# Order of the weight preparation around the first token group of the four-layer fused kernel

A Trainium2 kernel in Tile, reviewed for correctness before it was run.

## The reference

~~~python
import numpy as np
import jax
import jax.numpy as jnp
def _softmax(x, axis=-1):
    return jax.nn.softmax(x, axis=axis)
def _gelu(x):
    return jax.nn.gelu(x, approximate=True)
def _silu(x):
    return jax.nn.silu(x)
def _sigmoid(x):
    return jax.nn.sigmoid(x)
def _layernorm(x, axis=-1, eps=1e-05):
    m = jnp.mean(x, axis=axis, keepdims=True)
    v = jnp.var(x, axis=axis, keepdims=True)
    return (x - m) / jnp.sqrt(v + eps)
def _scatter_add(tgt, idx, src, axis=0):
    return tgt.at[idx].add(src)
def _segment_sum(src, seg, n):
    return jax.ops.segment_sum(src, seg, n)
kernel_name = 'mk_seq_postln_d2_jaxref_r4_9bc4da'
def setup_inputs(seed: int=0):
    np.random.seed(seed)
    _w = jnp.asarray
    def _L0_attn_setup():
        import jax, jax.numpy as jnp
        import numpy as np
        BLOCK_H = 32
        BLOCK_W = 32
        N_FEAT = 1024
        K_FEAT = 1024
        key = jax.random.key(seed)
        k1, k2, k3 = jax.random.split(key, 3)
        data = jax.random.normal(k1, (4, 256, K_FEAT), dtype=jnp.float32)
        weight = jax.random.normal(k2, (N_FEAT, K_FEAT), dtype=jnp.float32) * 0.02
        nb, kb = (N_FEAT // BLOCK_H, K_FEAT // BLOCK_W)
        block_pattern = jax.random.randint(k3, (nb, kb), 0, 2, dtype=jnp.int32)
        mask = jnp.repeat(jnp.repeat(block_pattern, BLOCK_H, axis=0), BLOCK_W, axis=1)
        return {'data': data, 'weight': weight, 'mask': mask}
    _L0_attn_in = _L0_attn_setup()
    def _L0_ffn_setup():
        import jax, jax.numpy as jnp
        import numpy as np
        LORA_RANK = 16
        LORA_ALPHA = 16
        LORA_SCALE = LORA_ALPHA / LORA_RANK
        key = jax.random.key(seed)
        k1, k2, k3, k4, k5 = jax.random.split(key, 5)
        B, S, D_IN, D_OUT, N_LORA, R = (8, 512, 1024, 1024, 3, LORA_RANK)
        std = 1.0 / np.sqrt(D_IN)
        x = jax.random.normal(k1, (B, S, D_IN), dtype=jnp.float32)
        weight = jax.random.truncated_normal(k2, -3.0, 3.0, (D_OUT, D_IN), dtype=jnp.float32) * std
        bias = jax.random.normal(k3, (D_OUT,), dtype=jnp.float32) * 0.01
        lora_A = jax.random.normal(k4, (N_LORA, R, D_IN), dtype=jnp.float32) * std
        lora_B = jax.random.normal(k5, (N_LORA, D_OUT, R), dtype=jnp.float32) * 0.02
        lora_start_indices = jnp.arange(4, dtype=jnp.int64) * 2
        return {'x': x, 'weight': weight, 'bias': bias, 'lora_A': lora_A, 'lora_B': lora_B, 'lora_start_indices': lora_start_indices}
    _L0_ffn_in = _L0_ffn_setup()
    def _L1_attn_setup():
        import jax, jax.numpy as jnp
        import numpy as np
        DEPTH, DIM, DFF, VOCAB = (4, 128, 512, 1024)
        EPS = 1e-05
        def layernorm(x, w, b):
            mu = jnp.mean(x, axis=-1, keepdims=True)
            var = jnp.mean((x - mu) ** 2, axis=-1, keepdims=True)
            return (x - mu) * jax.lax.rsqrt(var + EPS) * w + b
        def sconv(x, phazor_c, last_conv_c):
            B, L, D = x.shape
            r = jnp.abs(phazor_c)
            p = jnp.tanh(r) * jnp.exp(1j * jnp.angle(phazor_c))
            prog = p[None, :] ** jnp.arange(L, dtype=jnp.float32)[:, None]
            filt_fft = jnp.fft.fft(prog, n=2 * L, axis=0)
            x_fft = jnp.fft.fft(x.astype(jnp.complex64), n=2 * L, axis=1)
            conv = jnp.fft.ifft(filt_fft[None] * x_fft, axis=1)[:, :L]
            conv = conv + last_conv_c[None, None, :] * prog[None] * p[None, None, :]
            return conv.real.astype(x.dtype)
        def _forward(x, Win, bin, ln1_w, ln1_b, phz_re, phz_im, lc_re, lc_im, sc_lin, ln2_w, ln2_b, W1, b1, W2, b2, lnl_w, lnl_b, Wout, bout):
            h = jnp.einsum('blv,dv->bld', x, Win) + bin
            def body(h, p):
                l1w, l1b, pr, pi, lr, li, scl, l2w, l2b, w1, b1_, w2, b2_ = p
                y = jax.nn.silu(layernorm(h, l1w, l1b))
                y = sconv(y, pr + 1j * pi, lr + 1j * li)
                h = h + y * scl
                y = layernorm(h, l2w, l2b)
                y = jax.nn.silu(jnp.einsum('bld,fd->blf', y, w1) + b1_)
                y = jnp.einsum('blf,df->bld', y, w2) + b2_
                return (h + y, None)
            xs = (ln1_w, ln1_b, phz_re, phz_im, lc_re, lc_im, sc_lin, ln2_w, ln2_b, W1, b1, W2, b2)
            h, _ = jax.lax.scan(body, h, xs)
            h = layernorm(h, lnl_w, lnl_b)
            return jnp.einsum('bld,vd->blv', h, Wout) + bout
        key = jax.random.key(seed)
        ks = jax.random.split(key, 20)
        f32 = jnp.float32
        inp = {}
        inp['x'] = jax.random.normal(ks[0], (2, 1024, VOCAB), dtype=f32)
        inp['Win'] = jax.random.normal(ks[1], (DIM, VOCAB), dtype=f32) * VOCAB ** (-0.5)
        inp['bin'] = jnp.zeros((DIM,), f32)
        inp['ln1_w'] = jnp.ones((DEPTH, DIM), f32)
        inp['ln1_b'] = jnp.zeros((DEPTH, DIM), f32)
        ang = 2 * np.pi * jnp.arange(DIM, dtype=f32) / DIM
        mag = jnp.abs(jax.random.normal(ks[2], (DEPTH, DIM), dtype=f32))
        inp['phz_re'] = mag * jnp.cos(ang)[None]
        inp['phz_im'] = mag * jnp.sin(ang)[None]
        inp['lc_re'] = jax.random.normal(ks[3], (DEPTH, DIM), dtype=f32)
        inp['lc_im'] = jax.random.normal(ks[4], (DEPTH, DIM), dtype=f32)
        inp['sc_lin'] = jnp.ones((DEPTH, DIM), f32)
        inp['ln2_w'] = jnp.ones((DEPTH, DIM), f32)
        inp['ln2_b'] = jnp.zeros((DEPTH, DIM), f32)
        inp['W1'] = jax.random.normal(ks[5], (DEPTH, DFF, DIM), dtype=f32) * DIM ** (-0.5)
        inp['b1'] = jnp.zeros((DEPTH, DFF), f32)
        inp['W2'] = jax.random.normal(ks[6], (DEPTH, DIM, DFF), dtype=f32) * DFF ** (-0.5)
        inp['b2'] = jnp.zeros((DEPTH, DIM), f32)
        inp['lnl_w'] = jnp.ones((DIM,), f32)
        inp['lnl_b'] = jnp.zeros((DIM,), f32)
        inp['Wout'] = jax.random.normal(ks[7], (VOCAB, DIM), dtype=f32) * DIM ** (-0.5)
        inp['bout'] = jnp.zeros((VOCAB,), f32)
        return inp
    _L1_attn_in = _L1_attn_setup()
    def _L1_ffn_setup():
        import jax, jax.numpy as jnp
        import numpy as np
        IMAGE_START_POS = 34
        Q_START = IMAGE_START_POS + 144 + 1
        Q_END = -1
        LORA_ALPHA = 32
        LORA_RANK = 16
        SCALING = LORA_ALPHA / LORA_RANK
        key = jax.random.key(seed)
        ks = jax.random.split(key, 7)
        B_, S, D, O, E, R = (4, 512, 1024, 1024, 8, LORA_RANK)
        s = 0.02
        return {'x': jax.random.normal(ks[0], (B_, S, D), jnp.float32), 'W': jax.random.normal(ks[1], (O, D), jnp.float32) * s, 'b': jax.random.normal(ks[2], (O,), jnp.float32) * s, 'A': jax.random.normal(ks[3], (E, R, D), jnp.float32) * s, 'B': jax.random.normal(ks[4], (E, O, R), jnp.float32) * s, 'router_W': jax.random.normal(ks[5], (E, D), jnp.float32) * s, 'router_b': jax.random.normal(ks[6], (E,), jnp.float32) * s}
    _L1_ffn_in = _L1_ffn_setup()
    _d = {'L0_attn_data': _L0_attn_in['data'], 'L0_attn_weight': _L0_attn_in['weight'], 'L0_attn_mask': _L0_attn_in['mask'], 'L0_ffn_weight': _L0_ffn_in['weight'], 'L0_ffn_bias': _L0_ffn_in['bias'], 'L0_ffn_lora_A': _L0_ffn_in['lora_A'], 'L0_ffn_lora_B': _L0_ffn_in['lora_B'], 'L0_ffn_lora_start_indices': _L0_ffn_in['lora_start_indices'], 'L1_attn_Win': _L1_attn_in['Win'], 'L1_attn_bin': _L1_attn_in['bin'], 'L1_attn_ln1_w': _L1_attn_in['ln1_w'], 'L1_attn_ln1_b': _L1_attn_in['ln1_b'], 'L1_attn_phz_re': _L1_attn_in['phz_re'], 'L1_attn_phz_im': _L1_attn_in['phz_im'], 'L1_attn_lc_re': _L1_attn_in['lc_re'], 'L1_attn_lc_im': _L1_attn_in['lc_im'], 'L1_attn_sc_lin': _L1_attn_in['sc_lin'], 'L1_attn_ln2_w': _L1_attn_in['ln2_w'], 'L1_attn_ln2_b': _L1_attn_in['ln2_b'], 'L1_attn_W1': _L1_attn_in['W1'], 'L1_attn_b1': _L1_attn_in['b1'], 'L1_attn_W2': _L1_attn_in['W2'], 'L1_attn_b2': _L1_attn_in['b2'], 'L1_attn_lnl_w': _L1_attn_in['lnl_w'], 'L1_attn_lnl_b': _L1_attn_in['lnl_b'], 'L1_attn_Wout': _L1_attn_in['Wout'], 'L1_attn_bout': _L1_attn_in['bout'], 'L1_ffn_W': _L1_ffn_in['W'], 'L1_ffn_b': _L1_ffn_in['b'], 'L1_ffn_A': _L1_ffn_in['A'], 'L1_ffn_B': _L1_ffn_in['B'], 'L1_ffn_router_W': _L1_ffn_in['router_W'], 'L1_ffn_router_b': _L1_ffn_in['router_b']}
    _x0 = _d['L0_attn_data']
    _d['L0_attn_data'] = jax.random.normal(jax.random.fold_in(jax.random.key(seed), 1), (4, 1024, 1024), dtype=_x0.dtype)
    del _x0
    return _d
def reference(L0_attn_data, L0_attn_weight, L0_attn_mask, L0_ffn_weight, L0_ffn_bias, L0_ffn_lora_A, L0_ffn_lora_B, L0_ffn_lora_start_indices, L1_attn_Win, L1_attn_bin, L1_attn_ln1_w, L1_attn_ln1_b, L1_attn_phz_re, L1_attn_phz_im, L1_attn_lc_re, L1_attn_lc_im, L1_attn_sc_lin, L1_attn_ln2_w, L1_attn_ln2_b, L1_attn_W1, L1_attn_b1, L1_attn_W2, L1_attn_b2, L1_attn_lnl_w, L1_attn_lnl_b, L1_attn_Wout, L1_attn_bout, L1_ffn_W, L1_ffn_b, L1_ffn_A, L1_ffn_B, L1_ffn_router_W, L1_ffn_router_b):
    def _L0_attn_ref(data, weight, mask):
        import jax, jax.numpy as jnp
        import numpy as np
        BLOCK_H = 32
        BLOCK_W = 32
        N_FEAT = 1024
        K_FEAT = 1024
        N, K = weight.shape
        nb, kb = (N // BLOCK_H, K // BLOCK_W)
        block_mask = mask.reshape(nb, BLOCK_H, kb, BLOCK_W).astype(jnp.float32).sum(axis=(1, 3)) > 0
        elem_mask = jnp.repeat(jnp.repeat(block_mask, BLOCK_H, axis=0), BLOCK_W, axis=1)
        w_masked = weight * elem_mask.astype(weight.dtype)
        out = jnp.einsum('bsk,nk->bsn', data, w_masked)
        return out
    def _L0_ffn_ref(x, weight, bias, lora_A, lora_B, lora_start_indices):
        import jax, jax.numpy as jnp
        import numpy as np
        LORA_RANK = 16
        LORA_ALPHA = 16
        LORA_SCALE = LORA_ALPHA / LORA_RANK
        y = jnp.einsum('bsd,od->bso', x, weight) + bias
        B = x.shape[0]
        seg = jnp.searchsorted(lora_start_indices, jnp.arange(B), side='right') - 1
        adapter_idx = jnp.clip(seg - 1, 0, lora_A.shape[0] - 1)
        A = lora_A[adapter_idx]
        Bw = lora_B[adapter_idx]
        lo = jnp.einsum('bsr,bor->bso', jnp.einsum('bsd,brd->bsr', x, A), Bw) * LORA_SCALE
        use_lora = (seg > 0)[:, None, None]
        return y + jnp.where(use_lora, lo, jnp.zeros((), dtype=y.dtype))
    def _L1_attn_ref(x, Win, bin, ln1_w, ln1_b, phz_re, phz_im, lc_re, lc_im, sc_lin, ln2_w, ln2_b, W1, b1, W2, b2, lnl_w, lnl_b, Wout, bout):
        import jax, jax.numpy as jnp
        import numpy as np
        DEPTH, DIM, DFF, VOCAB = (4, 128, 512, 1024)
        EPS = 1e-05
        def layernorm(x, w, b):
            mu = jnp.mean(x, axis=-1, keepdims=True)
            var = jnp.mean((x - mu) ** 2, axis=-1, keepdims=True)
            return (x - mu) * jax.lax.rsqrt(var + EPS) * w + b
        def sconv(x, phazor_c, last_conv_c):
            B, L, D = x.shape
            r = jnp.abs(phazor_c)
            p = jnp.tanh(r) * jnp.exp(1j * jnp.angle(phazor_c))
            prog = p[None, :] ** jnp.arange(L, dtype=jnp.float32)[:, None]
            filt_fft = jnp.fft.fft(prog, n=2 * L, axis=0)
            x_fft = jnp.fft.fft(x.astype(jnp.complex64), n=2 * L, axis=1)
            conv = jnp.fft.ifft(filt_fft[None] * x_fft, axis=1)[:, :L]
            conv = conv + last_conv_c[None, None, :] * prog[None] * p[None, None, :]
            return conv.real.astype(x.dtype)
        def _forward(x, Win, bin, ln1_w, ln1_b, phz_re, phz_im, lc_re, lc_im, sc_lin, ln2_w, ln2_b, W1, b1, W2, b2, lnl_w, lnl_b, Wout, bout):
            h = jnp.einsum('blv,dv->bld', x, Win) + bin
            def body(h, p):
                l1w, l1b, pr, pi, lr, li, scl, l2w, l2b, w1, b1_, w2, b2_ = p
                y = jax.nn.silu(layernorm(h, l1w, l1b))
                y = sconv(y, pr + 1j * pi, lr + 1j * li)
                h = h + y * scl
                y = layernorm(h, l2w, l2b)
                y = jax.nn.silu(jnp.einsum('bld,fd->blf', y, w1) + b1_)
                y = jnp.einsum('blf,df->bld', y, w2) + b2_
                return (h + y, None)
            xs = (ln1_w, ln1_b, phz_re, phz_im, lc_re, lc_im, sc_lin, ln2_w, ln2_b, W1, b1, W2, b2)
            h, _ = jax.lax.scan(body, h, xs)
            h = layernorm(h, lnl_w, lnl_b)
            return jnp.einsum('bld,vd->blv', h, Wout) + bout
        return _forward(x, Win, bin, ln1_w, ln1_b, phz_re, phz_im, lc_re, lc_im, sc_lin, ln2_w, ln2_b, W1, b1, W2, b2, lnl_w, lnl_b, Wout, bout)
    def _L1_ffn_ref(x, W, b, A, B, router_W, router_b):
        import jax, jax.numpy as jnp
        import numpy as np
        IMAGE_START_POS = 34
        Q_START = IMAGE_START_POS + 144 + 1
        Q_END = -1
        LORA_ALPHA = 32
        LORA_RANK = 16
        SCALING = LORA_ALPHA / LORA_RANK
        x_q = x[:, Q_START:Q_END, :]
        q = x_q.mean(axis=1)
        logits = q @ router_W.T + router_b
        routing = jax.nn.softmax(logits, axis=-1)
        base = x @ W.T + b
        t = jnp.einsum('bsd,erd->bser', x, A)
        lora = jnp.einsum('bser,eor,be->bso', t, B, routing) * SCALING
        return base + lora
    x = L0_attn_data
    x = _layernorm(x + _L0_attn_ref(x, L0_attn_weight, L0_attn_mask), axis=-1)
    x = _layernorm(x + _L0_ffn_ref(x, L0_ffn_weight, L0_ffn_bias, L0_ffn_lora_A, L0_ffn_lora_B, L0_ffn_lora_start_indices), axis=-1)
    x = _layernorm(x + _L1_attn_ref(x, L1_attn_Win, L1_attn_bin, L1_attn_ln1_w, L1_attn_ln1_b, L1_attn_phz_re, L1_attn_phz_im, L1_attn_lc_re, L1_attn_lc_im, L1_attn_sc_lin, L1_attn_ln2_w, L1_attn_ln2_b, L1_attn_W1, L1_attn_b1, L1_attn_W2, L1_attn_b2, L1_attn_lnl_w, L1_attn_lnl_b, L1_attn_Wout, L1_attn_bout), axis=-1)
    x = _layernorm(x + _L1_ffn_ref(x, L1_ffn_W, L1_ffn_b, L1_ffn_A, L1_ffn_B, L1_ffn_router_W, L1_ffn_router_b), axis=-1)
    return x
_drawn_inputs = setup_inputs
def setup_inputs(seed=0):
    import zlib
    import numpy as np
    out = dict(_drawn_inputs(seed))
    spreads = {'L1_attn_bin': (0.0, 0.1),
     'L1_attn_ln1_w': (1.0, 0.2),
     'L1_attn_ln1_b': (0.0, 0.1),
     'L1_attn_sc_lin': (1.0, 0.2),
     'L1_attn_ln2_w': (1.0, 0.2),
     'L1_attn_ln2_b': (0.0, 0.458),
     'L1_attn_b1': (0.0, 0.268),
     'L1_attn_b2': (0.0, 0.1),
     'L1_attn_lnl_w': (1.0, 0.2),
     'L1_attn_lnl_b': (0.0, 0.1),
     'L1_attn_bout': (0.0, 0.1)}
    factors = {'L0_ffn_bias': 4.804,
     'L1_attn_lc_im': 2.891,
     'L1_ffn_b': 3.719,
     'L1_ffn_router_W': 4.211,
     'L1_ffn_router_b': 64.0}
    for name, (base, spread) in spreads.items():
        noise = np.random.default_rng([zlib.crc32(name.encode()), seed]).standard_normal(out[name].shape)
        drawn = base * np.exp(spread * noise) if base else spread * noise
        out[name] = jnp.asarray(drawn.astype(out[name].dtype))
    for name, factor in factors.items():
        out[name] = (out[name] * factor).astype(out[name].dtype)
    return out
~~~

## The kernel before

This version produced NaN or inf:

~~~text
NonfiniteError: win_s_73 has 131072 nan elements, 100%
~~~

~~~python
from contextlib import ExitStack
import concourse.bass as bass
import concourse.tile as tile
from concourse import mybir
from concourse._compat import with_exitstack
from concourse.bass import ds
from concourse.masks import make_identity
F32 = mybir.dt.float32
I32 = mybir.dt.int32
AF = mybir.ActivationFunctionType
ALU = mybir.AluOpType
AX = mybir.AxisListType
PSUM = bass.MemoryType.PSUM
P = 128
NB = 4
S = 1024
D = 1024
NT = NB * S // P
TB = S // P
KC = D // P
HF = 512
BLK = 32
N_LORA, R0 = 3, 16
N_EXP, R1 = 8, 16
LORA_SCALE0 = 1.0
LORA_SCALE1 = 2.0
Q_START, Q_STOP = 179, S - 1
DEPTH, DIM, DFF = 4, 128, 512
FC = DFF // P
EPS = 1e-5
U = 512
NU = NB * S // U
_NAMES = ["ln1_w", "ln1_b", "phz_re", "phz_im", "lc_re", "lc_im", "sc_lin", "ln2_w", "ln2_b", "b2"]
COL = {n: i * DEPTH for i, n in enumerate(_NAMES)}
COL["b1"] = len(_NAMES) * DEPTH
COL["bin"] = COL["b1"] + DEPTH * FC
COL["lnl_w"] = COL["bin"] + 1
COL["lnl_b"] = COL["bin"] + 2
NCOL = COL["bin"] + 3
@with_exitstack
def block_kernel(
    ctx: ExitStack,
    tc: tile.TileContext,
    x_d: bass.AP,
    xT_d: bass.AP,
    w0_d: bass.AP,
    mask_d: bass.AP,
    w1_d: bass.AP,
    bias1_d: bass.AP,
    a1_d: bass.AP,
    b1_d: bass.AP,
    start_d: bass.AP,
    win_d: bass.AP,
    par_d: bass.AP,
    mw1_d: bass.AP,
    mw2_d: bass.AP,
    wout_d: bass.AP,
    bout_d: bass.AP,
    w3_d: bass.AP,
    bias3_d: bass.AP,
    a3_d: bass.AP,
    b3_d: bass.AP,
    rw_d: bass.AP,
    rb_d: bass.AP,
    out_d: bass.AP,
):
    nc = tc.nc
    V, A, G, T = nc.vector, nc.scalar, nc.gpsimd, nc.tensor
    NR0 = N_LORA * R0
    NR1 = N_EXP * R1
    const = ctx.enter_context(tc.tile_pool(name="const", bufs=1))
    small = ctx.enter_context(tc.tile_pool(name="small", bufs=2))
    sb = ctx.enter_context(tc.tile_pool(name="sb", bufs=1))
    def dram(name, shape):
        return tc.dram_tile(shape, F32, name=name)
    a0_s = dram("a0_s", [KC, P, KC, P])
    a1_s = dram("a1_s", [KC, P, D])
    a3_s = dram("a3_s", [KC, P, D])
    lo_s = [dram(f"lo{i}_s", [P, D]) for i in range(4)]
    win_s = dram("win_s", [P, KC, DIM])
    wout_s = dram("wout_s", [P, D])
    bias3_s = dram("bias3_s", [1, D])
    mw_s = [dram(f"mw{l}_s", [P, 2 * DFF]) for l in range(DEPTH)]
    ct_s = [dram(f"ct{l}_s", [P, S]) for l in range(DEPTH)]
    sn_s = [dram(f"sn{l}_s", [P, S]) for l in range(DEPTH)]
    x3_s = [[dram(f"x3_{g}_{c}_s", [P, U]) for c in range(KC)] for g in range(NU)]
    x2_s = [[dram(f"x2_{g}_{c}_s", [P, U]) for c in range(KC)] for g in range(NU)]
    ident = const.tile([P, P], F32, name="ident")
    make_identity(nc, ident)
    ones = const.tile([P, P], F32, name="ones")
    G.memset(ones, 1.0)
    cen = const.tile([P, P], F32, name="cen")
    V.tensor_scalar(cen, ident, -1.0 / DIM, None, ALU.add)
    avg_d = const.tile([P, 32], F32, name="avg_d")
    G.memset(avg_d, 1.0 / D)
    avg_c = const.tile([P, 32], F32, name="avg_c")
    G.memset(avg_c, 1.0 / DIM)
    eps = const.tile([P, 1], F32, name="eps")
    G.memset(eps, EPS)
    par = const.tile([P, NCOL], F32, name="par")
    nc.sync.dma_start(par, par_d)
    def col(name, i=0):
        return par[:, COL[name] + i : COL[name] + i + 1]
    def cols(name, n=DEPTH):
        return par[:, COL[name] : COL[name] + n]
    rad = const.tile([P, DEPTH], F32, name="rad")
    g1i = const.tile([P, DEPTH], F32, name="g1i")
    g2i = const.tile([P, DEPTH], F32, name="g2i")
    b1c = const.tile([P, DEPTH * FC], F32, name="b1c")
    b2c = const.tile([P, DEPTH], F32, name="b2c")
    binc = const.tile([P, 1], F32, name="binc")
    bias1c = const.tile([P, KC], F32, name="bias1c")
    boutc = const.tile([P, KC], F32, name="boutc")
    csc = const.tile([P, DEPTH, P], F32, name="csc")
    sel = const.tile([NR0, NB], F32, name="sel")
    own = const.tile([P, N_EXP], F32, name="own")
    rw = const.tile([P, KC, N_EXP], F32, name="rw")
    rb = const.tile([P, N_EXP], F32, name="rb")
    def big(name, shape, tag, bufs):
        return sb.tile(shape, F32, name=name, tag=tag, bufs=bufs)
    def half_tile(name):
        return big(name, [P, U], "act", 16)
    def c4(name):
        return big(name, [P, D], "c4", 3)
    def w1_tile(c):
        return big(f"w1_{c}", [P, D], "w1", 8)
    def w3_tile(c):
        return big(f"w3_{c}", [P, D], "w3", 8)
    def z4_tile():
        return big("z4", [P, D], "z4", 2)
    def centre_rows(w, n, out=None):
        out = w if out is None else out
        rs = small.tile([P, 1], F32, name="crow", tag="crow", bufs=4)
        k = w.shape[0]
        A.activation(w, w, AF.Identity, accum_out=rs[:k])
        V.tensor_scalar(rs[:k], rs[:k], 1.0 / n, None, ALU.mult)
        V.tensor_scalar(out, w, rs[:k], None, ALU.subtract)
    def rstd_rows(pool, sums, n, avg, tag):
        seg = n // 4
        ps = pool.tile([P, S // 4], F32, name="var", tag=tag)
        for j in range(4):
            T.matmul(
                ps[ds(32 * j, 32), :seg], lhsT=avg, rhs=sums[:, ds(j * seg, seg)],
                start=True, stop=True, tile_position=(0, 32 * j),
            )
        sd = small.tile([P, S // 4], F32, name="sd", tag=tag, bufs=1)
        A.activation(sd[:, :seg], ps[:, :seg], AF.Sqrt, bias=eps)
        V.reciprocal(sd[:, :seg], sd[:, :seg])
        return sd, seg
    def spread(dst, sd, seg):
        for j in range(4):
            G.partition_broadcast(
                dst[:, ds(j * seg, seg)], sd[32 * j : 32 * j + 1, :seg], channels=P
            )
    w0 = []
    stp = ctx.enter_context(tc.tile_pool(name="ps_st", bufs=1, space=PSUM))
    with tc.tile_pool(name="ps_m", bufs=6, space=PSUM) as psm:
        blocks = const.tile([P, P], F32, name="blocks")
        G.memset(blocks, 0.0)
        for i in range(P // BLK):
            G.memset(blocks[ds(i * BLK, BLK), ds(i * BLK, BLK)], 1.0)
        def load_xT(g):
            xs = []
            for c in range(KC):
                x = big("xT", [P, U // P, P], "xT", KC)
                nc.sync.dma_start(
                    x, xT_d[ds(g * (U // P), U // P), :, c, :].rearrange("t p n -> p t n")
                )
                xs.append(x.rearrange("p t n -> p (t n)"))
            return xs
        xT = []
        for c in range(KC):
            mk = sb.tile([P, D], I32, name="mk", tag="c4", bufs=3)
            nc.sync.dma_start(mk, mask_d[ds(c * P, P), :])
            w = w3_tile(c)
            nc.sync.dma_start(w, w0_d[ds(c * P, P), :])
            x = big("xT", [P, U // P, P], "xT", KC)
            nc.sync.dma_start(x, xT_d[ds(0, U // P), :, c, :].rearrange("t p n -> p t n"))
            xT.append(x.rearrange("p t n -> p (t n)"))
            rows = small.tile([P, D // BLK], F32, name="rows", tag="rows")
            V.tensor_reduce(rows, mk.rearrange("p (n j) -> p n j", j=BLK), AX.X, ALU.add)
            sums = stp.tile([P, D // BLK], F32, name="sums", tag=("sd", "sc")[c % 2])
            T.matmul(sums, lhsT=blocks, rhs=rows, start=True, stop=True)
            keep = small.tile([P, D // BLK, 1], F32, name="keep", tag="keep")
            V.tensor_scalar(keep.rearrange("p n j -> p (n j)"), sums, 0.0, None, ALU.is_gt)
            w3d = w.rearrange("p (n j) -> p n j", j=BLK)
            V.tensor_tensor(w3d, w3d, keep.to_broadcast([P, D // BLK, BLK]), ALU.mult)
            V.tensor_tensor(w[:, ds(c * P, P)], w[:, ds(c * P, P)], ident, ALU.add)
            centre_rows(w, D)
            nc.sync.dma_start(
                a0_s[:, :, c, :].rearrange("o p n -> p o n"),
                w.rearrange("p (o n) -> p o n", n=P),
            )
            w0.append(w)
        first = [psm.tile([P, U], F32, name="first", tag="first") for _ in range(6)]
        for c in range(KC):
            for o in range(6):
                T.matmul(
                    first[o], lhsT=w0[c][:, ds(o * P, P)], rhs=xT[c],
                    start=(c == 0), stop=(c == KC - 1),
                )
        ssum0 = big("ssum", [P, U], "ssum", 2)
        def evict0(o, ps, ssum):
            z = half_tile("z1")
            A.copy(z, ps)
            if o == 0:
                A.activation(ssum, ps, AF.Square)
            else:
                sq = big("sq", [P, U], "sq", 2)
                A.activation(sq, ps, AF.Square)
                V.tensor_tensor(ssum, ssum, sq, ALU.add)
            return z
        z1 = [evict0(o, first[o], ssum0) for o in range(6)]
    mmp = ctx.enter_context(tc.tile_pool(name="ps_mm", bufs=3, space=PSUM))
    accp = ctx.enter_context(tc.tile_pool(name="ps_acc", bufs=1, space=PSUM))
    ap2 = ctx.enter_context(tc.tile_pool(name="ps_a", bufs=2, space=PSUM))
    def prep_weight(dst, tile_of, src):
        ws = []
        for c in range(KC):
            w = tile_of(c)
            nc.sync.dma_start(w, src[ds(c * P, P), :])
            V.tensor_tensor(w[:, ds(c * P, P)], w[:, ds(c * P, P)], ident, ALU.add)
            centre_rows(w, D)
            nc.sync.dma_start(dst[c], w)
            ws.append(w)
        return ws
    def prep_lora(a_d, b_d, ka, kb, n):
        at = c4("at_raw")
        a = at[:, : KC * n].rearrange("p (c n) -> p c n", n=n)
        nc.sync.dma_start(a, a_d)
        aT = c4("aT")
        for g in range(2):
            tp = stp.tile([P, HF], F32, name="aTp", tag="sd")
            for c in range(4):
                T.transpose(tp[:n, ds(c * P, P)], a[:, 4 * g + c, :], ident)
            A.copy(aT[:n, ds(g * HF, HF)], tp[:n, :])
        nc.sync.dma_start(lo_s[ka][:n, :], aT[:n, :])
        b = c4("b_raw")
        nc.sync.dma_start(b[:n, :], b_d)
        centre_rows(b[:n, :], D)
        nc.sync.dma_start(lo_s[kb][:n, :], b[:n, :])
    last_pe = [None]
    def in_turn(ins):
        if last_pe[0] is not None:
            tc.add_manual_dep(
                ins.ins, last_pe[0].ins.name,
                mybir.DependencyInfo(
                    mybir.DependencyClass.NoSync, mybir.DependencyReason.DATA
                ),
                reason="dense order",
            )
        last_pe[0] = ins
    def product(lhs, rhs, n):
        ps = mmp.tile([P, U], F32, name="mm", tag="mm")
        for c in range(n):
            ins = T.matmul(ps, lhsT=lhs(c), rhs=rhs(c), start=(c == 0), stop=(c == n - 1))
            if c == 0:
                in_turn(ins)
        return ps
    def norm_rows(ssum):
        rs = big("rs", [P, U], "rs", 3)
        sd, seg = rstd_rows(stp, ssum, U, avg_d, "sd")
        spread(rs, sd, seg)
        return rs
    def stage0(g):
        if g == 0:
            ssum, z = ssum0, z1
            xs, todo = xT, (6, 7)
        else:
            xs, todo = load_xT(g), range(KC)
            ssum, z = big("ssum", [P, U], "ssum", 2), []
        for o in todo:
            if g < 2:
                w = lambda c: w0[c][:, ds(o * P, P)]
            else:
                wo = big("a0", [P, KC, P], "a0", 2)
                nc.sync.dma_start(wo, a0_s[o])
                w = lambda c: wo[:, c, :]
            z.append(evict0(o, product(w, lambda c: xs[c], KC), ssum))
        return z, norm_rows(ssum)
    def merge(ws, ka, kb, n, gate):
        aT, b = c4("aT"), c4("b")
        nc.sync.dma_start(aT[:n, :], lo_s[ka][:n, :])
        nc.sync.dma_start(b[:n, :], lo_s[kb][:n, :])
        V.tensor_scalar(b[:n, :], b[:n, :], gate, None, ALU.mult)
        for c in range(KC):
            for j in range(2):
                ps = product(
                    lambda _: aT[:n, ds(c * P, P)], lambda _: b[:n, ds(j * HF, HF)], 1
                )
                V.tensor_tensor(
                    ws[c][:, ds(j * HF, HF)], ws[c][:, ds(j * HF, HF)], ps, ALU.add
                )
    def load_w(tile_of, src):
        ws = []
        for c in range(KC):
            w = tile_of(c)
            nc.sync.dma_start(w, src[c])
            ws.append(w)
        return ws
    def finish_ln(z, ssum, bias):
        rs = norm_rows(ssum)
        for c in range(KC):
            V.scalar_tensor_tensor(z[c], z[c], bias[:, c : c + 1], rs, ALU.add, ALU.mult)
    def square_in(c, z, bias, ssum):
        b = bias[:, c : c + 1]
        if c == 0:
            A.activation(ssum, z, AF.Square, bias=b)
        else:
            sq = big("sq", [P, U], "sq", 2)
            A.activation(sq, z, AF.Square, bias=b)
            V.tensor_tensor(ssum, ssum, sq, ALU.add)
    def stage1(g, z, rs, w1, h):
        ssum, z2 = big("ssum", [P, U], "ssum", 2), []
        for o in range(KC):
            ps = product(lambda c: w1[c][:, ds(o * P, P)], lambda c: z[c], KC)
            y = half_tile("z2")
            V.tensor_tensor(y, ps, rs, ALU.mult)
            square_in(o, y, bias1c, ssum)
            z2.append(y)
        finish_ln(z2, ssum, bias1c)
        win = c4("win")
        nc.sync.dma_start(win, win_s.rearrange("p c n -> p (c n)"))
        for c in range(KC):
            nc.sync.dma_start(x2_s[g][c], z2[c])
        ps = product(lambda c: win[:, ds(c * DIM, DIM)], lambda c: z2[c], KC)
        A.activation(h[:, ds((g % 2) * U, U)], ps, AF.Identity, bias=binc)
    def leave(g, h):
        wo = c4("wout")
        nc.sync.dma_start(wo, wout_s)
        ssum, z = big("ssum", [P, U], "ssum", 2), []
        for o in range(KC):
            xr = big("x2r", [P, U], "x2r", 2)
            nc.sync.dma_start(xr, x2_s[g][o])
            ps = product(
                lambda _: wo[:, ds(o * P, P)], lambda _: h[:, ds((g % 2) * U, U)], 1
            )
            y = half_tile("x3")
            V.tensor_tensor(y, ps, xr, ALU.add)
            square_in(o, y, boutc, ssum)
            z.append(y)
        finish_ln(z, ssum, boutc)
        if g % 2 == 0:
            qs[g // 2] = small.tile([P, 2, KC], F32, name="qs", tag="qs")
        lo, hi = ((Q_START, U), (0, Q_STOP - U))[g % 2]
        for c in range(KC):
            nc.sync.dma_start(x3_s[g][c], z[c])
            junk = big("sq", [P, U], "sq", 2)
            A.activation(
                junk[:, lo:hi], z[c][:, lo:hi], AF.Identity,
                accum_out=qs[g // 2][:, g % 2, c : c + 1],
            )
    def route(qs):
        q = small.tile([P, KC], F32, name="q", tag="q")
        V.tensor_tensor(q, qs[:, 0, :], qs[:, 1, :], ALU.add)
        V.tensor_scalar(q, q, 1.0 / (Q_STOP - Q_START), None, ALU.mult)
        lg = stp.tile([P, N_EXP], F32, name="lg", tag="sd")
        for c in range(KC):
            qr = small.tile([P, P], F32, name="qr", tag="qr")
            V.tensor_scalar(qr, ones, q[:, c : c + 1], None, ALU.mult)
            T.matmul(lg, lhsT=qr, rhs=rw[:, c, :], start=(c == 0), stop=(c == KC - 1))
        e = small.tile([P, N_EXP], F32, name="e", tag="e")
        V.tensor_tensor(e, lg, rb, ALU.add)
        mx = small.tile([P, 1], F32, name="mx", tag="mx")
        V.tensor_reduce(mx, e, AX.X, ALU.max)
        V.tensor_scalar(e, e, mx, None, ALU.subtract)
        A.activation(e, e, AF.Exp)
        tot = small.tile([P, 1], F32, name="tot", tag="tot")
        V.tensor_reduce(tot, e, AX.X, ALU.add)
        V.reciprocal(tot, tot)
        V.tensor_tensor(e, e, own, ALU.mult)
        mine = small.tile([P, 1], F32, name="mine", tag="mine")
        V.tensor_reduce(mine, e, AX.X, ALU.add)
        g = small.tile([P, 1], F32, name="gate", tag="gate")
        V.tensor_scalar(g, mine, tot, LORA_SCALE1, ALU.mult, ALU.mult)
        return g
    def stage3(g, w3):
        xs = []
        for c in range(KC):
            x = half_tile("x3")
            nc.sync.dma_start(x, x3_s[g][c])
            xs.append(x)
        bias = c4("bias3")
        nc.sync.dma_start(bias, bias3_s.partition_broadcast(P))
        for t in range(U // P):
            z = z4_tile()
            st = small.tile([P, 2], F32, name="st4", tag="st4", bufs=4)
            for j in range(2):
                js = ds(j * HF, HF)
                ps = product(
                    lambda c: xs[c][:, ds(t * P, P)], lambda c: w3[c][:, js], KC
                )
                V.tensor_tensor(z[:, js], ps, bias[:, js], ALU.add)
                sq = big("sq", [P, U], "sq", 2)
                A.activation(sq, z[:, js], AF.Square, accum_out=st[:, j : j + 1])
            r = small.tile([P, 1], F32, name="r4", tag="r4", bufs=4)
            V.tensor_scalar(st[:, 1:2], st[:, 1:2], 1.0 / D, EPS, ALU.mult, ALU.add)
            A.activation(r, st[:, 0:1], AF.Sqrt, bias=st[:, 1:2], scale=1.0 / D)
            V.reciprocal(r, r)
            V.tensor_scalar(z, z, r, None, ALU.mult)
            nc.sync.dma_start(out_d[ds(g * U + t * P, P), :], z)
    def channel_rs(h):
        sq = big("csq", [P, S], "t", 3)
        A.activation(sq, h, AF.Square)
        sd, seg = rstd_rows(stp, sq, S, avg_c, "sc")
        rs = big("crs", [P, S], "t", 3)
        spread(rs, sd, seg)
        return rs
    def sequence(h):
        for l in range(DEPTH):
            ct, sn = big("ct", [P, S], "ct", 1), big("sn", [P, S], "sn", 1)
            nc.sync.dma_start(ct, ct_s[l])
            nc.sync.dma_start(sn, sn_s[l])
            mw = big("mw", [P, 2 * DFF], "mw", 1)
            nc.sync.dma_start(mw, mw_s[l])
            y = channel_rs(h)
            V.tensor_tensor(y, h, y, ALU.mult)
            A.activation(y, y, AF.Silu, bias=col("ln1_b", l), scale=col("ln1_w", l))
            u = big("u", [P, S], "t", 3)
            decay = rad[:, l : l + 1].to_broadcast([P, S])
            V.tensor_tensor(u, ct, y, ALU.mult)
            V.tensor_tensor_scan(u, decay, u, g1i[:, l : l + 1], ALU.mult, ALU.add)
            V.tensor_tensor(y, sn, y, ALU.mult)
            V.tensor_tensor_scan(y, decay, y, g2i[:, l : l + 1], ALU.mult, ALU.add)
            V.tensor_tensor(u, ct, u, ALU.mult)
            V.tensor_tensor(y, sn, y, ALU.mult)
            V.tensor_tensor(u, u, y, ALU.add)
            for j in range(2):
                js = ds(j * HF, HF)
                cv = ap2.tile([P, HF], F32, name="cv", tag="a")
                T.matmul(cv, lhsT=csc[:, l, :], rhs=u[:, js], start=True, stop=True)
                V.tensor_tensor(h[:, js], h[:, js], cv, ALU.add)
            y = channel_rs(h)
            V.tensor_tensor(y, h, y, ALU.mult)
            for j in range(2):
                js = ds(j * HF, HF)
                o2 = accp.tile([P, HF], F32, name="o2", tag="o2")
                for f in range(FC):
                    a = ap2.tile([P, HF], F32, name="a_ps", tag="a")
                    T.matmul(a, lhsT=mw[:, ds(f * P, P)], rhs=y[:, js], start=True, stop=True)
                    s = big("a_sb", [P, HF], "a_sb", 3)
                    A.activation(s, a, AF.Silu, bias=b1c[:, l * FC + f : l * FC + f + 1])
                    T.matmul(
                        o2, lhsT=mw[:, ds(DFF + f * DIM, DIM)], rhs=s,
                        start=(f == 0), stop=(f == FC - 1),
                    )
                V.scalar_tensor_tensor(
                    h[:, js], o2, b2c[:, l : l + 1], h[:, js], ALU.add, ALU.add
                )
        y = channel_rs(h)
        V.tensor_tensor(h, h, y, ALU.mult)
    hs, gates, w3s = {}, {}, {}
    qs = {}
    def enter(g, w1):
        z, rs = stage0(g)
        stage1(g, z, rs, w1, hs[g // 2])
    def first_of(b, w1):
        hs[b] = big(f"h{b}", [P, S], "h", 2)
        merge(w1, 0, 1, NR0, sel[:, b : b + 1])
    def gated(b, tile_of):
        w3 = load_w(tile_of, a3_s)
        merge(w3, 2, 3, NR1, route(qs[b]))
        return w3
    w1 = prep_weight(a1_s, w1_tile, w1_d)
    prep_lora(a1_d, b1_d, 0, 1, NR0)
    starts = small.tile([NR0, 4], I32, name="starts", bufs=1)
    nc.sync.dma_start(starts, start_d.partition_broadcast(NR0))
    startf = small.tile([NR0, 4], F32, name="startf", bufs=1)
    V.tensor_copy(startf, starts)
    need = small.tile([NR0, 1], F32, name="need", bufs=1)
    G.memset(need, 2.0)
    for n in range(1, N_LORA):
        G.affine_select(
            out=need, in_=need, compare_op=ALU.is_ge, fill=2.0 + n,
            base=n * R0 - 1, pattern=[[0, 1]], channel_multiplier=-1,
        )
    for b in range(NB):
        le = small.tile([NR0, 4], F32, name="le")
        V.tensor_scalar(le, startf, float(b), None, ALU.is_le)
        cnt = small.tile([NR0, 1], F32, name="cnt")
        V.tensor_reduce(cnt, le, AX.X, ALU.add)
        V.tensor_scalar(
            sel[:, b : b + 1], cnt, need, LORA_SCALE0, ALU.is_equal, ALU.mult
        )
    braw = small.tile([2 * KC, P], F32, name="braw", bufs=1)
    nc.sync.dma_start(braw[:KC, :], bias1_d.rearrange("o (c p) -> (o c) p", p=P))
    nc.sync.dma_start(braw[KC:, :], bout_d.rearrange("o (c p) -> (o c) p", p=P))
    btp = stp.tile([P, 2 * KC], F32, name="btp", tag="sd")
    T.transpose(btp, braw, ident[: 2 * KC, : 2 * KC])
    bcol = small.tile([P, 2 * KC], F32, name="bcol", bufs=1)
    V.tensor_copy(bcol, btp)
    def centre_cols(dst, src):
        tot = stp.tile([P, KC], F32, name="tot", tag="sd")
        T.matmul(tot, lhsT=ones, rhs=src, start=True, stop=True)
        m = small.tile([P, 1], F32, name="mcol")
        V.tensor_reduce(m, tot, AX.X, ALU.add)
        V.tensor_scalar(m, m, 1.0 / D, None, ALU.mult)
        V.tensor_scalar(dst, src, m, None, ALU.subtract)
    centre_cols(bias1c, bcol[:, :KC])
    first_of(0, w1)
    enter(0, w1)
    win = c4("win_raw")
    win3 = win.rearrange("p (c n) -> p c n", n=DIM)
    nc.sync.dma_start(win3, win_d)
    wr = small.tile([P, KC, 1], F32, name="wr", bufs=1)
    V.tensor_reduce(wr.rearrange("p c o -> p (c o)"), win3, AX.X, ALU.add)
    V.tensor_scalar(wr, wr, 1.0 / DIM, None, ALU.mult)
    V.tensor_tensor(win3, win3, wr.to_broadcast([P, KC, DIM]), ALU.subtract)
    nc.sync.dma_start(win_s, win3)
    for dst, src, n in ((binc, cols("bin", 1), 1), (b2c, cols("b2"), DEPTH)):
        cp = stp.tile([P, DEPTH], F32, name="cp", tag="sd")
        T.matmul(cp[:, :n], lhsT=cen, rhs=src, start=True, stop=True)
        V.tensor_copy(dst, cp[:, :n])
    for l in range(DEPTH):
        V.tensor_scalar(csc[:, l, :], cen, col("sc_lin", l), None, ALU.mult)
        mw = c4("mw_raw")
        nc.sync.dma_start(mw[:, :DFF], mw1_d[l])
        bp = stp.tile([P, FC], F32, name="bp", tag="sd")
        for f in range(FC):
            T.matmul(
                bp[:, f : f + 1], lhsT=mw[:, ds(f * P, P)], rhs=col("ln2_b", l),
                start=True, stop=True,
            )
        V.tensor_tensor(
            b1c[:, ds(l * FC, FC)], par[:, ds(COL["b1"] + l * FC, FC)], bp, ALU.add
        )
        V.tensor_scalar(mw[:, :DFF], mw[:, :DFF], col("ln2_w", l), None, ALU.mult)
        m2 = mw[:, DFF:].rearrange("p (f n) -> p f n", n=DIM)
        nc.sync.dma_start(m2, mw2_d[l])
        mr = small.tile([P, FC, 1], F32, name="mr")
        V.tensor_reduce(mr.rearrange("p f o -> p (f o)"), m2, AX.X, ALU.add)
        V.tensor_scalar(mr, mr, 1.0 / DIM, None, ALU.mult)
        V.tensor_tensor(m2, m2, mr.to_broadcast([P, FC, DIM]), ALU.subtract)
        nc.sync.dma_start(mw_s[l], mw)
    wo = c4("wout_raw")
    nc.sync.dma_start(wo, wout_d)
    op = stp.tile([P, KC], F32, name="op", tag="sd")
    for c in range(KC):
        T.matmul(
            op[:, c : c + 1], lhsT=wo[:, ds(c * P, P)], rhs=col("lnl_b"),
            start=True, stop=True,
        )
    V.tensor_tensor(bcol[:, KC:], bcol[:, KC:], op, ALU.add)
    centre_cols(boutc, bcol[:, KC:])
    V.tensor_scalar(wo, wo, col("lnl_w"), None, ALU.mult)
    centre_rows(wo, D)
    nc.sync.dma_start(wout_s, wo)
    NLV = 10
    pc = small.tile([P, NLV, DEPTH], F32, name="pc", bufs=1)
    ps = small.tile([P, NLV, DEPTH], F32, name="ps", bufs=1)
    def new(tag, bufs=None):
        return small.tile([P, DEPTH], F32, name=tag, tag=tag, bufs=bufs)
    re, im = cols("phz_re"), cols("phz_im")
    m, t0, t1 = new("m", 1), new("t0"), new("t1")
    V.tensor_scalar(t0, re, -1.0, None, ALU.mult)
    V.tensor_tensor(m, re, t0, ALU.max)
    V.tensor_tensor(m, m, im, ALU.max)
    V.tensor_scalar(t1, im, -1.0, None, ALU.mult)
    V.tensor_tensor(m, m, t1, ALU.max)
    ms, a, b = new("ms", 1), new("a", 1), new("b", 1)
    V.tensor_scalar(ms, m, 1e-30, None, ALU.max)
    V.reciprocal(ms, ms)
    V.tensor_tensor(a, re, ms, ALU.mult)
    V.tensor_tensor(b, im, ms, ALU.mult)
    def sumsq(dst, u, v):
        w = new("sq4")
        V.tensor_tensor(dst, u, u, ALU.mult)
        V.tensor_tensor(w, v, v, ALU.mult)
        V.tensor_tensor(dst, dst, w, ALU.add)
    q, z, nrm, inv = new("q4", 1), new("z", 1), new("nrm", 1), new("inv", 1)
    sumsq(q, a, b)
    V.tensor_scalar(z, q, 1e-20, None, ALU.is_lt)
    V.tensor_tensor(a, a, z, ALU.add)
    V.tensor_tensor(q, q, z, ALU.add)
    A.activation(nrm, q, AF.Sqrt)
    V.reciprocal(inv, nrm)
    V.tensor_tensor(inv, inv, q, ALU.mult)
    V.tensor_tensor(nrm, nrm, inv, ALU.add)
    V.tensor_scalar(nrm, nrm, 0.5, None, ALU.mult)
    V.reciprocal(inv, nrm)
    V.tensor_tensor(pc[:, 0, :], a, inv, ALU.mult)
    V.tensor_tensor(ps[:, 0, :], b, inv, ALU.mult)
    V.tensor_tensor(nrm, nrm, m, ALU.mult)
    A.activation(rad, nrm, AF.Tanh)
    def unit(c, s):
        f = new("f")
        sumsq(f, c, s)
        V.tensor_scalar(f, f, -0.5, 1.5, ALU.mult, ALU.add)
        V.tensor_tensor(c, c, f, ALU.mult)
        V.tensor_tensor(s, s, f, ALU.mult)
    unit(pc[:, 0, :], ps[:, 0, :])
    for k in range(1, NLV):
        c0, s0, c1, s1 = pc[:, k - 1, :], ps[:, k - 1, :], pc[:, k, :], ps[:, k, :]
        w, v = new("w"), new("v")
        V.tensor_tensor(w, s0, s0, ALU.mult)
        V.tensor_tensor(v, c0, c0, ALU.mult)
        V.tensor_tensor(c1, v, w, ALU.subtract)
        V.scalar_tensor_tensor(s1, c0, 2.0, s0, ALU.mult, ALU.mult)
        unit(c1, s1)
    w, v = new("w"), new("v")
    V.tensor_tensor(w, pc[:, 0, :], cols("lc_re"), ALU.mult)
    V.tensor_tensor(v, ps[:, 0, :], cols("lc_im"), ALU.mult)
    V.tensor_tensor(g1i, w, v, ALU.subtract)
    w, v = new("w"), new("v")
    V.tensor_tensor(w, pc[:, 0, :], cols("lc_im"), ALU.mult)
    V.tensor_tensor(v, ps[:, 0, :], cols("lc_re"), ALU.mult)
    V.tensor_tensor(w, w, v, ALU.add)
    V.tensor_scalar(g2i, w, -1.0, None, ALU.mult)
    for l in range(DEPTH):
        ct, sn = big("ct", [P, S], "ct", 1), big("sn", [P, S], "sn", 1)
        V.memset(ct[:, 0:1], 1.0)
        V.memset(sn[:, 0:1], 0.0)
        for k in range(NLV):
            n = 1 << k
            ck, sk = pc[:, k, l : l + 1], ps[:, k, l : l + 1]
            lo, hi = ds(0, n), ds(n, n)
            w1t = big("w1t", [P, S], "t", 3)
            V.tensor_scalar(w1t[:, :n], sn[:, lo], sk, None, ALU.mult)
            V.scalar_tensor_tensor(
                ct[:, hi], ct[:, lo], ck, w1t[:, :n], ALU.mult, ALU.subtract
            )
            w2t = big("w2t", [P, S], "t", 3)
            V.tensor_scalar(w2t[:, :n], ct[:, lo], sk, None, ALU.mult)
            V.scalar_tensor_tensor(
                sn[:, hi], sn[:, lo], ck, w2t[:, :n], ALU.mult, ALU.add
            )
        nc.sync.dma_start(ct_s[l], ct)
        nc.sync.dma_start(sn_s[l], sn)
    G.memset(own, 1.0)
    G.affine_select(
        out=own, in_=own, compare_op=ALU.is_ge, fill=0.0,
        base=0, pattern=[[-R1, N_EXP]], channel_multiplier=1,
    )
    G.affine_select(
        out=own, in_=own, compare_op=ALU.is_ge, fill=0.0,
        base=R1 - 1, pattern=[[R1, N_EXP]], channel_multiplier=-1,
    )
    nc.sync.dma_start(rw, rw_d)
    nc.sync.dma_start(rb, rb_d.partition_broadcast(P))
    enter(1, w1)
    sequence(hs[0])
    prep_lora(a3_d, b3_d, 2, 3, NR1)
    b3r = c4("b3r")[:1, :]
    nc.sync.dma_start(b3r, bias3_d)
    centre_rows(b3r, D)
    nc.sync.dma_start(bias3_s, b3r)
    prep_weight(a3_s, lambda c: z4_tile(), w3_d)
    w1 = load_w(w1_tile, a1_s)
    first_of(1, w1)
    enter(2, w1)
    enter(3, w1)
    sequence(hs[1])
    w1 = load_w(w1_tile, a1_s)
    leave(0, hs[0])
    leave(1, hs[0])
    first_of(2, w1)
    enter(4, w1)
    enter(5, w1)
    sequence(hs[2])
    leave(2, hs[1])
    w1 = load_w(w1_tile, a1_s)
    w3 = gated(0, w3_tile)
    stage3(0, w3)
    leave(3, hs[1])
    stage3(1, w3)
    first_of(3, w1)
    enter(6, w1)
    w3 = gated(1, w3_tile)
    enter(7, w1)
    sequence(hs[3])
    stage3(2, w3)
    leave(4, hs[2])
    stage3(3, w3)
    leave(5, hs[2])
    w3 = gated(2, w3_tile)
    stage3(4, w3)
    leave(6, hs[3])
    leave(7, hs[3])
    w3b = gated(3, w1_tile)
    stage3(5, w3)
    stage3(6, w3b)
    stage3(7, w3b)
def _layout(inputs):
    import numpy as np
    g = {k: np.asarray(v) for k, v in inputs.items()}
    def chunked(w):
        return w.reshape(w.shape[0], KC, P).transpose(2, 1, 0)
    x = g["L0_attn_data"].reshape(NB * S, D)
    p = {k[len("L1_attn_"):]: v for k, v in g.items() if k.startswith("L1_attn_")}
    par = [p[n].T for n in _NAMES]
    par.append(p["b1"].reshape(DEPTH * FC, P).T)
    par += [p[n].reshape(DIM, 1) for n in ("bin", "lnl_w", "lnl_b")]
    arrays = {
        "x": x,
        "xT": x.reshape(NT, P, KC, P).transpose(0, 3, 2, 1),
        "w0": g["L0_attn_weight"].T,
        "mask": g["L0_attn_mask"].T,
        "w1": g["L0_ffn_weight"].T,
        "bias1": g["L0_ffn_bias"].reshape(1, D),
        "a1": chunked(g["L0_ffn_lora_A"].reshape(N_LORA * R0, D)),
        "b1": g["L0_ffn_lora_B"].transpose(0, 2, 1).reshape(N_LORA * R0, D),
        "starts": g["L0_ffn_lora_start_indices"].reshape(1, 4),
        "win": chunked(p["Win"]),
        "par": np.concatenate(par, axis=1),
        "mw1": p["W1"].transpose(0, 2, 1),
        "mw2": p["W2"].reshape(DEPTH, DIM, FC, P).transpose(0, 3, 2, 1),
        "wout": p["Wout"].T,
        "bout": p["bout"].reshape(1, D),
        "w3": g["L1_ffn_W"].T,
        "bias3": g["L1_ffn_b"].reshape(1, D),
        "a3": chunked(g["L1_ffn_A"].reshape(N_EXP * R1, D)),
        "b3": g["L1_ffn_B"].transpose(0, 2, 1).reshape(N_EXP * R1, D),
        "rw": chunked(g["L1_ffn_router_W"]),
        "rb": g["L1_ffn_router_b"].reshape(1, N_EXP),
    }
    return {f"in_{k}_dram": np.ascontiguousarray(v) for k, v in arrays.items()}
def kernel(**inputs):
    import concourse.bacc as _bacc
    from concourse.bass_utils import run_bass_kernel_spmd as _run
    nc = _bacc.Bacc("TRN2", target_bir_lowering=False, num_devices=1)
    arrays = _layout(inputs)
    args = [
        nc.dram_tensor(n, a.shape, mybir.dt.from_np(a.dtype), kind="ExternalInput").ap()
        for n, a in arrays.items()
    ]
    args.append(nc.dram_tensor("out_0_dram", (NB * S, D), F32, kind="ExternalOutput").ap())
    with tile.TileContext(nc) as tc:
        block_kernel(tc, *args)
    r = _run(nc, [arrays], core_ids=[0])
    return r.results[0]["out_0_dram"].reshape(NB, S, D)
~~~

## The change

The kernel runs four post-layernorm layers fused, with weights centred and folded on chip and staged through DRAM tiles. This change moves the preparation of the `Win` projection ahead of the first group. `win_s` is then centred and stored before `first_of(0, w1)` and `enter(0, w1)`, where `stage1` loads it. The remaining small preparation still follows group 0, so that it can overlap with that group's matmuls.

~~~diff
--- before.py
+++ after.py
@@ -496,18 +496,18 @@
         V.tensor_reduce(m, tot, AX.X, ALU.add)
         V.tensor_scalar(m, m, 1.0 / D, None, ALU.mult)
         V.tensor_scalar(dst, src, m, None, ALU.subtract)
     centre_cols(bias1c, bcol[:, :KC])
-    first_of(0, w1)
-    enter(0, w1)
     win = c4("win_raw")
     win3 = win.rearrange("p (c n) -> p c n", n=DIM)
     nc.sync.dma_start(win3, win_d)
     wr = small.tile([P, KC, 1], F32, name="wr", bufs=1)
     V.tensor_reduce(wr.rearrange("p c o -> p (c o)"), win3, AX.X, ALU.add)
     V.tensor_scalar(wr, wr, 1.0 / DIM, None, ALU.mult)
     V.tensor_tensor(win3, win3, wr.to_broadcast([P, KC, DIM]), ALU.subtract)
     nc.sync.dma_start(win_s, win3)
+    first_of(0, w1)
+    enter(0, w1)
     for dst, src, n in ((binc, cols("bin", 1), 1), (b2c, cols("b2"), DEPTH)):
         cp = stp.tile([P, DEPTH], F32, name="cp", tag="sd")
         T.matmul(cp[:, :n], lhsT=cen, rhs=src, start=True, stop=True)
         V.tensor_copy(dst, cp[:, :n])
~~~

## The check

The check is the build for the chip, then a run in the instruction-level simulator with its race detector on. The run must end, and the outputs must be finite and agree with the reference within bounds. The ways it can end:

A. it passes
B. a data race: two accesses to the same memory (SBUF, PSUM or DRAM) that nothing orders, a PSUM bank conflict among them
C. a semaphore race: a wait that different increments can meet, or an increment or clear that is not ordered with a wait and can change what the wait sees
D. deadlock or hang: instructions wait on each other for ever, whether the build finds the cycle, the simulator stops, or the run times out
E. NaN or inf turns up in an output or on the way
F. wrong values: finite, but they differ from the reference by more than the check allows
G. a read of memory that was never written or still holds another tile's data, or an access out of bounds
H. the build refuses the kernel: no space, an operand or instruction that the hardware rules do not allow, or a check of the builder such as low-precision accumulation
I. the chip stops the program with an error

## The review, before the run

**What the move settles.** `stage1` loads `nc.sync.dma_start(win, win_s.rearrange(...))`. The only writer is `nc.sync.dma_start(win_s, win3)`, which now precedes `enter(0, w1)` in the code. Tile therefore sees a read after a write on the DRAM tile and orders the two. The write covers [128, 8, 128], which is all 131072 elements that were NaN before.

**What else `enter(0, w1)` reads.**
- `w0`, `xT`, `z1`, `ssum0`: written in the first block. Safe.
- `w1`, `lo_s[0]`, `lo_s[1]`: written by `prep_weight` and `prep_lora` before the call. Safe.
- `sel[:, 0:1]`: written by the `for b in range(NB)` loop before the call. Safe.
- `bias1c`: written by `centre_cols(bias1c, bcol[:, :KC])` before the call. Safe.
- `eps`, `avg_d`: set at the top. Safe.
- `binc`: read by the last line of `stage1`, `A.activation(h[:, ds((g % 2) * U, U)], ps, AF.Identity, bias=binc)`. Its only writer is `V.tensor_copy(dst, cp[:, :n])` in the loop over `((binc, cols("bin", 1), 1), (b2c, ...))`. That loop still stands after `enter(0, w1)`.

**The doubtful place: `binc`.** It is a [128, 1] tile of the `const` pool with `bufs=1` and a name of its own, so nothing wrote those bytes earlier. The read comes first in the code, so the later copy is tracked as a write after a read and must wait for the activation. Scheduling cannot rescue it.

The simulator fills unwritten memory with NaN, so the bias is 128 NaN out of 128. As the Trainium skill's page "ScalarE: Activation LUTs" says, an activation applies its function to scale times input plus bias. Columns 0 to 511 of `hs[0]` would therefore all be NaN. From there NaN reaches `channel_rs`, the scan, `leave(0, ...)` and the output.

Group 1 would see a valid `binc`, but batch 0 is already spoiled. The earlier version had the same early read of `binc` and still built and ran as far as `win_s`, so a build refusal for this pattern is unlikely. The bytes belong to no earlier tile, so the stale-tile refusal does not apply either.

**Constants that later stages need.**
- `b2c`, `csc`, `b1c`, `mw_s`, `rad`, `g1i`, `g2i`, `ct_s`, `sn_s`: first used in `sequence(hs[0])`, after their writers.
- `boutc`, `wout_s`: first used in `leave(0, ...)`, after their writers.
- `own`, `rw`, `rb`, `bias3_s`, `a3_s`, `lo_s[2]`, `lo_s[3]`: first used in `gated` or `stage3`, after their writers.

**Slots.** Tag `c4` has 3 slots. The order is now `at_raw`, `aT`, `b_raw`, `win_raw`, then `aT` and `b` of `merge`, then `win`. `win_raw` is freed once its store to `win_s` ends, and that store waits on nothing in group 0. No cycle appears. The edges from `in_turn` keep the same order among products, since the moved block issues no matmul.

**PSUM.** `ps_st` holds 2 banks (`sd`, `sc`). The first block adds 6. Later pools add 3 + 1 + 2. Both phases total 8 banks. Accumulation groups have their own tiles, or are single matmuls at distinct columns or distinct partitions.

**Shapes of the moved code.** `wr` is [128, 8, 1], broadcast to [128, 8, 128] over `win3`. The reduction over `AX.X` gives [128, 8]. Correct.

**Semaphores and races.** Tile generates all of them, and the move adds no manual synchronisation.

**Least trust:** `bias=binc` in `stage1` for `g == 0`.

Chances: A 3%, B 2%, C 1%, D 2%, E 83%, F 2%, G 5%, H 2%, I 0%.

Forecast: E

## The result

The version read memory that it had not written, or went out of bounds.

~~~text
RuntimeError: Attempt to read data for sbuf tensor binc_238 (id: 18) accessed memory that's uninitialized
~~~

## The repair

A later version passed the same check. Against the failing version:

~~~diff
--- before.py
+++ after.py
@@ -505,12 +505,12 @@
     V.tensor_scalar(wr, wr, 1.0 / DIM, None, ALU.mult)
     V.tensor_tensor(win3, win3, wr.to_broadcast([P, KC, DIM]), ALU.subtract)
     nc.sync.dma_start(win_s, win3)
-    first_of(0, w1)
-    enter(0, w1)
     for dst, src, n in ((binc, cols("bin", 1), 1), (b2c, cols("b2"), DEPTH)):
         cp = stp.tile([P, DEPTH], F32, name="cp", tag="sd")
         T.matmul(cp[:, :n], lhsT=cen, rhs=src, start=True, stop=True)
         V.tensor_copy(dst, cp[:, :n])
+    first_of(0, w1)
+    enter(0, w1)
     for l in range(DEPTH):
         V.tensor_scalar(csc[:, l, :], cen, col("sc_lin", l), None, ALU.mult)
         mw = c4("mw_raw")
~~~

## Which parts matter

Each of these was run through the same check:

- only the part of the repair at lines 514 to 514 (from `for l in range(DEPTH):`) of the failing version: read memory that it had not written, or went out of bounds, as before

## Why

**The fault.** `binc` is created by `binc = const.tile([P, 1], F32, name="binc")`. Its only writer is `V.tensor_copy(dst, cp[:, :n])`, in the loop over `((binc, cols("bin", 1), 1), (b2c, cols("b2"), DEPTH))`. The failing version puts that loop after `enter(0, w1)`.

`enter(0, w1)` runs `stage1`, whose last line is `A.activation(h[:, ds((g % 2) * U, U)], ps, AF.Identity, bias=binc)`. For `g = 0` this reads `binc` before any line has written it.

**How the message comes about.** In code order the events are: the tile is declared, the group 0 activation reads it as its bias, then the copy writes it. Dependencies are tracked in that order, so the later copy is a write after a read and has to wait for the activation. The scheduler may not bring it forward. The simulator then refuses the read and names the tile: `Attempt to read data for sbuf tensor binc_238`. Group 1's read is not the cause, because `enter(1, w1)` stands after the copy.

**Relation to the earlier failure.** The version before had the same early read of `binc`. It also read `win_s` before its writer, and that read comes first: `stage1` loads `win` and multiplies by it to produce the `ps` that the activation takes. The report was therefore `win_s_73 has 131072 nan elements`, and 128 × 8 × 128 = 131072 is the whole tile. The change moved the writer of `win_s` ahead of the reader. That uncovered the second instance of the same ordering mistake.

**What the repair does.** It removes `first_of(0, w1)` and `enter(0, w1)` from before the `binc` loop and puts them back after it. `V.tensor_copy` into `binc` now precedes the activation in code, so the activation gets a real read-after-write dependency. This cures the fault: the bias is the centred `bin` column, as the algorithm needs, and the later version passed.

**Which part decides.** The run with only the insertion before `for l in range(DEPTH):` failed as before. In that version the early calls still stand, so group 0 reads `binc` too soon whatever is called afterwards. The insertion alone is therefore not enough; this repair needs the removal of the early calls as well.

The removal alone was not run. By the code, `hs[0]` would then never be created, and `enter(1, w1)` would fail on `hs[g // 2]`. The two halves of the repair belong together.

**What has nothing to do with it.** `b2c` is filled by the same loop, but its first reader is `sequence(hs[0])`, so it needed no move. The `win_s` preparation was already in the right place. The loop over `DEPTH`, the `wout` preparation and the phase tables may stay after group 0, since their results are first read in `sequence` or `leave`.

**What is not settled.** The two messages differ in kind: a NaN report for a DRAM tile, and a refused read for an SBUF tile. Nothing shown states the rule by which the tool picks one or the other.

## On a chip

It would do harm on a chip: the ordering puts the read before the write there too, so columns 0 to 511 of `hs[0]` would get whatever bytes SBUF held as their bias, and batch 0 would be wrong from there on unless those bytes happened to hold the right bias. The order rests on the code, and the use of the bias on the Trainium skill's page "ScalarE: Activation LUTs"; what those bytes would hold is shown nowhere.

## The review in hindsight

The review named the cause exactly: the tile, the reading line, the writing line, group 0, and the write-after-read edge that rules out a rescue by scheduling. It still chose E, at 83%, with 5% on G.

The step that went wrong is "The simulator fills unwritten memory with NaN, so the bias is 128 NaN out of 128". It assumed that the read would be let through and the NaN would travel on to the output. The sentence "The bytes belong to no earlier tile, so the stale-tile refusal does not apply either" treated stale tiles as the only ground for a refusal.

The one precedent at hand was weaker than it looked. `win_s` is a DRAM tile moved by a DMA, while `binc` is an SBUF operand read directly by an engine, so the earlier NaN report said little about how this read would be treated. The definition of G also names "a read of memory that was never written", which is literally what the review had proved. The code alone does not show which message the tool raises, so the letters E and G deserved a closer split.

The decisive step was right: listing everything that `enter(0, w1)` reads and finding the writer of each.

## What to carry to other kernels

When a call stands ahead of setup code, list every tile that it reads, through all the functions it calls, and find a writer of each that stands earlier in the code; curing the first one reported can uncover the next. A dependency tracker that follows code order turns a late writer into a write after a read, so it keeps the mistake and does not repair it. A never-written SBUF operand can be refused at the read itself, even where an unwritten DRAM tile was reported as NaN.
